# A change to a kernel

A Trainium2 kernel in raw Bass. Each change is traced through the code before it is run; then its result is given, and at the end why.

## The kernel

This version passes the check below. Parts that the changes do not touch are left out, as marked.

~~~python
from contextlib import ExitStack
import numpy as np
import concourse.bass as bass
from concourse import mybir
F32 = mybir.dt.float32
F16 = mybir.dt.float16
I32 = mybir.dt.int32
ALU = mybir.AluOpType
ACT = mybir.ActivationFunctionType
AX = mybir.AxisListType
P = 128
N_NODES = 3125
D = 256
KD = D // P
# ... lines 15 to 17 left out
NP = NT * P
# ... lines 19 to 29 left out
BANKS = 3
# ... lines 31 to 41 left out
SOLID = 12
# ... lines 43 to 49 left out
BANK = 512
# ... lines 51 to 77 left out
        def sem(name):
            self.held.append(self.nc.alloc_semaphore(tag + name))
            return self.held[-1]
# ... lines 81 to 83 left out
def tile_loop(engine, step, n=2, ahead=0, behind=0):
    first = max(1, -(-behind // n))
    whole = (NT - ahead) // n
    for t in range(first * n):
        step(t // n, t % n)
    with engine.Fori(first, whole) as k:
        for b in range(n):
            step(k, b)
    for t in range(whole * n, NT):
        step(t // n, t % n)
def past(t):
    return isinstance(t, int) and t >= NT
def early(t):
    return isinstance(t, int) and t < 0
def rows(t):
    return bass.ds(t * P, P)
def used_rows(t, whole=False):
# ... lines 101 to 109 left out
def build_counts(nc, ins, cst, dr):
    with ExitStack() as ctx:
        sb = lambda n, s, d=F32: ctx.enter_context(nc.sbuf_tensor(n, s, d))
        sem = cst.semaphores.stage("graph_")
        pb = lambda n: ctx.enter_context(nc.psum_tensor(n, [P, BANK], F32))
# ... lines 115 to 133 left out
        key_row, key_place, key_rel, key_node = (sb(f"key_{n}", [P, NWIN], F16) for n in ("row", "place", "rel", "node"))
# ... lines 135 to 145 left out
        node_at, place_at, far_at = sb("node_at", [P, NP // SLOW_N]), sb("place_at", [P, NT // SLOW_S]), sb("far_at", [P, NT // SLOW_S])
        cell_no = sb("cell_no", [P, SLOW_S * SLOW_N], F16)
        ps = [pb(f"ps_counts{i}") for i in range(2 * BANKS)]
# ... lines 149 to 153 left out
        beyond_ready, counted, block_ready, begin_ready = (sem("beyond_ready"), sem("counted"), sem("block_ready"),
                                                           sem("begin_ready"))
# ... lines 156 to 164 left out
        LIMITS = (NBLOCK, NP // SLOW_N, NT // SLOW_S)
# ... lines 166 to 177 left out
        with nc.Block() as block:
            @block.sync
            def _(sp):
# ... lines 181 to 191 left out
                sp.dma_start(dr.x0[N_NODES:NP, :], zeros[0:NP - N_NODES, :]).then_inc(filled, 16)
                sp.wait_ge(filled, 16 * 2)
            @block.gpsimd
            def _(pool):
                iota = lambda out, pattern, base=0, step=0: nc.gpsimd.iota(
                    out, pattern, base=base, channel_multiplier=step, allow_small_or_imprecise_dtypes=True)
                nc.gpsimd.memset(tail[:], TAG + (NOWHERE << 16)).then_inc(padded, 1)
                iota(base[:], [[WIN, NWIN]])
                iota(limit[:], [[WIN * P, WG]], step=WIN)
# ... lines 201 to 203 left out
                nc.gpsimd.affine_select(out=cst.ident[:], in_=cst.ident[:], compare_op=ALU.not_equal, fill=1.0,
                                        base=0, pattern=[[-1, P]], channel_multiplier=1).then_inc(consts, 1)
                iota(row_no[:], [[1, P], [0, SUB]])
                iota(place_no[:], [[1, PLACES], [0, SUB]]).then_inc(consts, 1)
# ... lines 208 to 228 left out
                nc.gpsimd.affine_select(out=pick_degree[:], in_=pick_degree[:], compare_op=ALU.not_equal, fill=1.0,
                                        base=-(REL_ROW + N_REL), pattern=[[0, 1]], channel_multiplier=1)
                iota(edge_no[:].rearrange("p (k r) -> p k r", k=KB), [[BLOCK, KB], [ECOLS, EROWS]], step=1)
                iota(node_at[:], [[SLOW_N, NP // SLOW_N]])
                iota(place_at[:], [[SLOW_S, NT // SLOW_S]])
                iota(cell_no[:], [[1, SLOW_S * SLOW_N]]).then_inc(slow_consts, 1)
                pool.wait_ge(bank_done, ALL_MOVED)
                nc.gpsimd.memset(cst.counts[:, :, STEPS * WSTEP * WIN:NP], 0.0).then_inc(padded, 1)
            @block.vector
            def _(dve):
# ... lines 239 to 263 left out
                for part in (slice(0, 1), slice(1, WG)):
# ... lines 265 to 271 left out
                    nc.vector.scalar_tensor_tensor(begin[:, part], block_no[:, part], float(BLOCK), inside[:, part], ALU.mult, ALU.add)
                    dve.drain()
                    nc.vector.tensor_copy(begin_i[:, part], begin[:, part]).then_inc(begin_ready, 1)
                def unpack(lo, hi, n):
# ... lines 276 to 298 left out
                    nc.vector.scalar_tensor_tensor(key_place[:, lo:hi], s, float(WIN), key_node[:, lo:hi], ALU.mult,
                                                   ALU.add).then_inc(keyed, 1)
                    dve.drain()
                def step(it, b):
                    dve.wait_ge(placed, it + 1)
                    def one_hot(out, numbers, keys, n):
                        mine = keys[:, bass.ds(it * WSTEP, WSTEP)].rearrange("p (a j) -> p a j", a=BANKS)
                        return nc.vector.tensor_tensor(out, numbers[:, 0:n, :].unsqueeze(1).to_broadcast([P, BANKS, n, SUB]),
                                                       mine.unsqueeze(2).to_broadcast([P, BANKS, n, SUB]), ALU.is_equal)
# ... lines 308 to 330 left out
                for i, n in enumerate(LIMITS):
                    last = nc.vector.tensor_scalar(trips_i[:, i:i + 1], trips[:, 0:1], float(n - 1), 1.0, ALU.mult, ALU.add)
# ... lines 333 to 341 left out
                edge, node, tile_no, rel, row, u, low_u, key, node_key, tile_off = (x.bitcast(F32) for x in words_of[0:10])
# ... lines 343 to 348 left out
                def slow_step(block, t, c, k):
# ... lines 350 to 357 left out
                    for to, of in ((node, f_node), (tile_no, f_tile), (rel, f_rel), (row, f_row)):
# ... lines 359 to 361 left out
                    nc.vector.tensor_scalar(low_u, node, -float(WIN), None, ALU.add)
# ... lines 363 to 385 left out
                    nc.vector.scalar_tensor_tensor(key, key, float(SLOW_N), tile_off, ALU.mult, ALU.add)
# ... lines 387 to 392 left out
                    nc.vector.tensor_scalar(is_cell, cell_no[here, :], key, None, ALU.is_equal)
                    nc.vector.tensor_scalar(is_cell_row, cell_no[here, 0:P], row, None, ALU.is_equal)
                    nc.vector.tensor_scalar(is_cell_node, cell_no[here, 0:SLOW_N], node_key, None, ALU.is_equal)
                    nc.vector.tensor_scalar(is_cell_rel[:, 0:N_REL], cell_no[here, 0:N_REL], rel, None, ALU.is_equal).then_inc(slow_hot, 1)
                    dve.wait_ge(slow_done, k + 1)
                    to = cst.counts[:, bass.ds(c * SLOW_S, SLOW_S), bass.ds(t * SLOW_N, SLOW_N)]
                    nc.vector.tensor_tensor(to, ps[0][:, 0:SLOW_S * SLOW_N].rearrange("p (s n) -> p s n", n=SLOW_N), to, ALU.add)
                    dve.drain()
                    to = cst.counts[REST_ROWS, NT - 1, bass.ds(t * SLOW_N, SLOW_N)]
                    nc.vector.tensor_tensor(to, ps[1][REST_ROWS, 0:SLOW_N], to, ALU.add)
                    dve.drain()
                slow_loop(dve, slow_step)
                dve.sem_inc(slow_finished, 1)
# ... lines 406 to 414 left out
            def _(pe):
                pe.sem_inc(bank_done, BANKS * 2)
                pe.sem_inc(placed, 2)
# ... lines 418 to 432 left out
                def step(it, b):
                    pe.wait_ge(hot, it + 1)
                    for a in range(BANKS):
                        bank = ps[b * BANKS + a]
# ... lines 437 to 442 left out
                    for a in range(BANKS):
                        bank = ps[b * BANKS + a]
# ... lines 445 to 474 left out
                def slow_step(block, t, c, k):
                    pe.wait_ge(slow_hot, k + 1)
                    nc.tensor.matmul(ps[0][:, 0:SLOW_S * SLOW_N], is_cell_row, is_cell, start=True, stop=True, skip_group_check=True)
                    nc.tensor.matmul(ps[1][REST_ROWS, 0:SLOW_N], is_cell_rel, is_cell_node, start=True, stop=True,
# ... lines 479 to 487 left out
            def _(act):
                act.dma_start(raw[:, 2], ins["edge_type_16"].rearrange("(p e) -> p e", p=EROWS)).then_inc(edge_loaded, 16)
                nc.scalar.preload_act_table(ACT.Copy)
                act.sem_inc(moved, BANKS * 2)
                def step(it, b):
                    for a in range(BANKS):
                        act.wait_ge(bank_done, (it + 2) * BANKS + a + 1)
                        nc.scalar.copy(cst.counts[:, :, bass.ds((it * BANKS + a) * SUB * WIN, SUB * WIN)].rearrange("p s (j n) -> p s j n", j=SUB),
                                       ps[b * BANKS + a][:, 0:SUB * PLACES].rearrange("p (j s n) -> p s j n", j=SUB, n=WIN)).then_inc(moved, 1)
# ... lines 497 to 519 left out
def project(nc, ins, cst, dr, layer, source, parts, room, stages, earlier, source_stored):
    norm = layer == 0
    sem = cst.semaphores.stage(f"proj{layer}_")
    weights, bias, w_loaded = cst.layer_weights, cst.layer_bias, cst.layer_loaded
    w_count = 16 * LAYER_LOADS * (layer + 1)
    B = 4
# ... lines 526 to 535 left out
    loop = lambda engine, step, ahead=3: tile_loop(engine, step, n=B, ahead=ahead, behind=2)
# ... lines 537 to 543 left out
    def sync(sp):
        def step(k, b):
            t = k * B + b
            if not past(t + B):
                sp.wait_ge(normed if norm else turned, t + 1)
                if source_stored is not None:
                    sp.sem_inc(row_free, 1)
# ... lines 551 to 553 left out
        loop(sp, step, B)
# ... lines 555 to 564 left out
    def tensor(pe):
# ... lines 566 to 568 left out
        def step(k, buf):
            t, b = k * B + buf, buf % 2
            if not past(t + 1):
                turn(pe, t + 1, k + (buf + 1) // B, (buf + 1) % B)
            pe.wait_ge(hT_ready, t + 1)
            if not early(t - 2):
                pe.wait_ge(own_ready, t - 1)
            for ps, lo, done in ((ps_n, D, part_product), (ps_o, 0, product)):
                for c in range(KD):
                    last = nc.tensor.matmul(ps[b][:, 0:D], hT[b][:, c, :], weights[:, c, lo:lo + D],
                                            start=c == 0, stop=c == KD - 1)
                last.then_inc(done, 1)
        loop(pe, step)
    def scalar(act):
# ... lines 583 to 590 left out
        def step(k, buf):
            t, b = k * B + buf, buf % 2
            if not past(t + 1):
                if not early(t - 1):
# ... lines 595 to 599 left out
            if norm and not past(t + 3):
# ... lines 601 to 605 left out
        loop(act, step)
    def vector(dve):
# ... lines 608 to 613 left out
        def step(k, buf):
            t, b = k * B + buf, buf % 2
            if norm and not past(t + 2):
                dve.wait_ge(turned, t + 1)
                apply(t + 2, (buf + 2) % B)
            if norm and not past(t + 3):
                measure(k + (buf + 3) // B, (buf + 3) % B)
            dve.wait_ge(hi_ready, t + 1)
            if not early(t - 2):
# ... lines 623 to 626 left out
            if not early(t - 2):
# ... lines 628 to 640 left out
        loop(dve, step)
    def gpsimd(pool):
# ... lines 643 to 648 left out
        tile_loop(pool, step)
# ... lines 650 to 653 left out
def aggregate(nc, ins, cst, dr, tag, parts, target, room, stages, mine, earlier, following=None, relu=False, residual=None,
              mixture=None, next_layer=None):
    sem = cst.semaphores.stage(tag)
    own, total, out, ps = room.own_in, room.total, room.out, room.ps
# ... lines 658 to 662 left out
        before, inner, xn, xT, stats = room.before, room.inner, room.xn, room.xT, room.stats
# ... lines 664 to 671 left out
    loop = lambda engine, step: tile_loop(engine, step, ahead=2, behind=3 if mixture is not None else 0)
    def sync(sp):
# ... lines 674 to 677 left out
        def store_tokens(u, b):
            sp.wait_ge(normed, u + 1)
            sp.dma_start(dr.tokens[rows(u), :], xn[b][:]).then_inc(tokens_stored[b], 16)
        def step(k, b):
            t = k * 2 + b
            if following is not None and past(t + 2) and not past(t + 1):
# ... lines 684 to 686 left out
            if not past(t + 2):
                load(t + 2, b)
            if mixture is not None and not early(t - 1):
# ... lines 690 to 695 left out
        if mixture is not None:
            sp.dma_start(weights[:], router.rearrange("(k p) e -> p k e", p=P)).then_inc(w_loaded, 16)
            for to, row in ((bias[:], router_bias), (scale, gamma), (shift, beta)):
                sp.dma_start(to, row.partition_broadcast(P)).then_inc(w_loaded, 16)
        for b in range(2):
            sp.wait_ge(mine.stored[b], 16 * uses(b))
        loop(sp, step)
# ... lines 703 to 707 left out
    def tensor(pe):
# ... lines 709 to 721 left out
        def step(k, b):
# ... lines 723 to 725 left out
            if following is not None and past(t + 1):
                following.first_turn(pe)
            for s in range(NT):
                if early(t - 1):
                    pe.wait_ge(mine.lo_ready, s + 1)
                last = nc.tensor.matmul(ps[b][:], cst.counts[:, s, bass.ds(t * P, P)],
                                        parts[:, s, :], start=s == 0, stop=s == NT - 1)
            last.then_inc(summed, 1)
            if mixture is not None:
                if not early(t - 3):
                    score(t - 3, 1 - b)
                if not early(t - 2):
# ... lines 738 to 742 left out
        loop(pe, step)
# ... lines 744 to 748 left out
    def scalar(act):
# ... lines 750 to 752 left out
        def step(k, b):
            t = k * 2 + b
            if not early(t - 2):
# ... lines 756 to 759 left out
        if mixture is not None:
            loop(act, step)
            for u in (NT - 2, NT - 1):
                copy_turned(u, u % 2)
    def vector(dve):
        def token(u, b, stores):
# ... lines 766 to 771 left out
            if not early(u - 2):
# ... lines 773 to 778 left out
        def step(k, b):
# ... lines 780 to 783 left out
            nc.vector.tensor_copy(total[b][:], ps[b][:, 0:D])
            dve.drain()
            nc.vector.scalar_tensor_tensor(total[b][:], ps[b][:, D:2 * D], 1.0 / LO_SCALE, total[b][:],
# ... lines 787 to 802 left out
            if not early(t - 1):
# ... lines 804 to 808 left out
            if not early(t - 3):
# ... lines 810 to 813 left out
        if mixture is not None:
            for b in range(2):
                dve.wait_ge(mine.stored[b], 16 * uses(b))
            dve.sem_inc(logit_ready, 2)
        loop(dve, step)
# ... lines 819 to 825 left out
def run_layers(nc, ins, cst, dr, parts, mixture):
    sources, targets = (dr.x0, dr.h1, dr.h2), (dr.h1, dr.h2, dr.x1)
    with ExitStack() as ctx:
        sb = lambda n, s, d=F32: ctx.enter_context(nc.sbuf_tensor("layer_" + n, s, d))
        pair = lambda n, s, d=F32: [sb(f"{n}{b}", s, d) for b in range(2)]
        bank = lambda n, s: [ctx.enter_context(nc.psum_tensor(f"layer_{n}{b}", s, F32)) for b in range(2)]
        room = Room()
        room.hT, room.rest, room.own, room.small = pair("hT", [P, KD, P]), pair("rest", [P, D]), pair("own", [P, D]), pair("small", [P, 10])
        room.own_in, room.total, room.out = [a[:] for a in pair("own_in", [P, D])], pair("total", [P, D]), pair("out", [P, D])
        room.hn = [a[:] for a in room.total]
        room.before, room.scale, room.shift = cst.layer_rows[0:2], cst.layer_rows[2], cst.layer_rows[3]
# ... lines 837 to 841 left out
        room.ps = bank("ps", [P, 2 * D])
        projects, sums = [Stages() for _ in range(LAYERS)], [Stages() for _ in range(LAYERS)]
        for layer in range(LAYERS):
# ... lines 845 to 847 left out
            aggregate(nc, ins, cst, dr, f"agg{layer}_", parts, targets[layer], room, sums[layer], projects[layer],
# ... lines 849 to 851 left out
        with nc.Block() as block:
            @block.sync
            def _(sp):
# ... lines 855 to 859 left out
            def _(pe):
# ... lines 861 to 865 left out
            def _(act):
# ... lines 867 to 870 left out
            def _(dve):
# ... lines 872 to 875 left out
            def _(pool):
                for layer in range(LAYERS):
                    projects[layer].gpsimd(pool)
def tile_ends(nc, engine, plan, experts):
    _, ends = nc.values_load_multi_w_load_instructions(plan.bounds[0:1, experts, 1:2].rearrange("p e c -> p (e c)"),
                                                       engines=[engine.engine], min_val=1, max_val=plan.most)
    return ends
class Choice:
    def __init__(self, stack, nc, tag, E):
        sb = lambda n, s: stack.enter_context(nc.sbuf_tensor(tag + n, s, F32))
        self.expert_no, self.key = sb("expert_no", [P, NT, E]), sb("key", [P, NT, E])
        self.chosen = sb("chosen", [P, 2, NT, E])
        self.top = [sb(f"top{c}", [P, NT]) for c in range(2)]
        self.least = sb("least", [P, NT])
def number_experts(nc, choice, E):
    return nc.gpsimd.iota(choice.expert_no[:], [[0, NT], [1, E]], base=0, channel_multiplier=0,
                          allow_small_or_imprecise_dtypes=True)
def choose_two(nc, dve, choice, logit, E, part, numbered):
    n = part.stop - part.start
    wide = lambda a: a[:, part].unsqueeze(2).to_broadcast([P, n, E])
    scores, key, expert_no, least = logit[:, part], choice.key[:, part], choice.expert_no[:, part], choice.least[:, part]
    for c in range(2):
        top, chosen = choice.top[c][:, part], choice.chosen[:, c, part]
        nc.vector.tensor_reduce(top, scores, AX.X, ALU.max)
        dve.drain()
        nc.vector.tensor_tensor(key, scores, wide(choice.top[c]), ALU.is_equal)
# ... lines 902 to 908 left out
        nc.vector.tensor_tensor(chosen, key, wide(choice.least), ALU.is_equal)
        dve.drain()
        if c == 0:
            nc.vector.scalar_tensor_tensor(scores, chosen, -3e38, scores, ALU.mult, ALU.add)
            dve.drain()
def route(nc, cst, dr, tag, E, plan, expert_weights, old, choice, logit=None):
    with ExitStack() as ctx:
        sb = lambda n, s, d=F32: ctx.enter_context(nc.sbuf_tensor(tag + n, s, d))
        sem = cst.semaphores.stage(tag)
        pb = lambda n, s: ctx.enter_context(nc.psum_tensor(tag + n, s, F32))
        MT = plan.token.shape[1]
        BITS = P.bit_length() - 1
        HALF = NP // 2
# ... lines 922 to 924 left out
        top, least, key, chosen, expert_no = choice.top, choice.least, choice.key, choice.chosen, choice.expert_no
# ... lines 926 to 937 left out
        number = sb("number", [P, P, NT], F16)
        token_no, token_code = sb("token_no", [P, NT], F16), sb("token_code", [P, NT], F16)
        at_place = [sb(f"at_place{c}", [P, P, NT], F16) for c in range(2)]
        token_at = [sb("token_at0", [P, MT, NT], F16)[:], number[:, 0:MT, :]]
        code, second, empty, free_row = (a[:].rearrange("p t e -> p (t e)")[:, i * MT:(i + 1) * MT]
                                         for a in (key, expert_no) for i in range(2))
        spare_row = sb("spare_row", [P, 1])
        ps_rank, ps_sum = pb("ps_rank", [P, BANK]), pb("ps_sum", [P, BANK])
        ps_token = [pb(f"ps_token{c}", [P, BANK]) for c in range(2)]
        experts_numbered = sem("experts_numbered")
        consts, numbered, minus_ready, running = sem("consts"), sem("numbered"), sem("minus_ready"), sem("running")
        gap_ready, exp_ready, picked, summed, ranked, placed, tokens_known = (
            sem("gap_ready"), sem("exp_ready"), sem("picked"), sem("summed"), sem("ranked"), sem("placed"), sem("tokens_known"))
        token_ready, bounds_ready = sem("token_ready"), sem("bounds_ready")
        with nc.Block(no_gpsimd_drain=True) as block:
            @block.sync
            def _(sp):
# ... lines 955 to 964 left out
            def _(act):
# ... lines 966 to 971 left out
            def _(pe):
# ... lines 973 to 981 left out
                for c in range(2):
                    for i, piece in enumerate(PIECES[c]):
                        pe.wait_ge(placed, c + i + 1)
                        for t in range(piece.start, piece.stop):
                            last = nc.tensor.matmul(ps_token[c][:, 0:MT], at_place[c][:, :, t], token_at[c][:, :, t],
# ... lines 987 to 989 left out
            def _(dve):
                if logit is not None:
                    choose_two(nc, dve, choice, logit, E, slice(0, NT), experts_numbered)
                nc.vector.tensor_tensor(either[:].rearrange("p e t -> p t e"), chosen[:, 0], chosen[:, 1], ALU.add).then_inc(
# ... lines 994 to 1001 left out
                nc.vector.tensor_scalar(tiles_i[:], ps_sum[:, 0:E], float(P - 1), None, ALU.add)
# ... lines 1003 to 1015 left out
                nc.vector.scalar_tensor_tensor(slot.rearrange("p t e -> p e t"), base[:].unsqueeze(2).to_broadcast([P, E, NT]),
                                               float(P), ps_rank[:, 0:NT * E].rearrange("p (e t) -> p e t", t=NT),
                                               ALU.mult, ALU.add)
                dve.drain()
                for c in range(2):
                    nc.vector.tensor_tensor(chosen[:, c], slot, chosen[:, c], ALU.mult)
                dve.drain()
                nc.vector.tensor_reduce(slot_f[:], chosen[:], AX.X, ALU.add)
# ... lines 1024 to 1034 left out
                for c in range(2):
                    for piece in PIECES[c]:
                        to_all = lambda a, n: a[:, piece].unsqueeze(1).to_broadcast([P, n, piece.stop - piece.start])
                        nc.vector.tensor_tensor(at_place[c][:, :, piece], number[:, :, piece], to_all(slot_at[0][:, c], P),
                                                ALU.is_equal)
                        if c > 0:
                            dve.drain()
                        nc.vector.tensor_tensor(token_at[c][:, :, piece], number[:, 0:MT, piece], to_all(slot_at[1][:, c], MT),
                                                ALU.is_equal)
                        dve.drain()
                        nc.vector.tensor_tensor(token_at[c][:, :, piece], token_at[c][:, :, piece], to_all(token_code[:], MT),
# ... lines 1046 to 1053 left out
                nc.vector.tensor_copy(code, ps_token[0][:, 0:MT])
                dve.drain()
                dve.wait_ge(tokens_known, 2)
                nc.vector.tensor_tensor(code, ps_token[1][:, 0:MT], code, ALU.add)
                dve.drain()
# ... lines 1059 to 1071 stand in the diff
                                                                         allow_small_or_imprecise_dtypes=True)
                if logit is not None:
                    number_experts(nc, choice, E).then_inc(experts_numbered, 1)
                nc.gpsimd.memset(ones[:], 1.0)
                nc.gpsimd.memset(first_of[:], 1.0)
                pool.drain()
                nc.gpsimd.memset(first_of[:, :, 0:1], 0.0).then_inc(consts, 1)
# ... lines 1079 to 1085 stand in the diff
                for b in range(2):
                    pool.indirect_dma_start(expert_weights.fetched[:, b, :], None, dr.tokens, bass.IndirectOffsetOnAxis(
                        ap=plan.token[:, b:b + 1], axis=0)).then_inc(expert_weights.fetch_done[b], 16)
def open_experts(ctx, nc, cst, tag, experts, w1, w2, b1, b2, buffers, shelf=()):
    weights = Weights()
    sb = lambda n, s: ctx.enter_context(nc.sbuf_tensor(tag + n, s, F32))
    sem = cst.semaphores.stage(tag)
    homes = list(shelf) + [sb(f"rows{b}", [P, KH * D])[:] for b in range(2 * buffers - len(shelf))]
    weights.up = [homes[2 * b].rearrange("p (k h) -> p k h", k=KD) for b in range(buffers)]
# ... lines 1095 to 1107 left out
def run_experts(nc, cst, dr, tag, weights, function, plan):
    with ExitStack() as ctx:
        sb = lambda n, s, d=F32: ctx.enter_context(nc.sbuf_tensor(tag + n, s, d))
        sem = cst.semaphores.stage(tag)
        pb = lambda n, s: ctx.enter_context(nc.psum_tensor(tag + n, s, F32))
        E, B = weights.experts, weights.buffers
        up, down, w_loaded = weights.up, weights.down, weights.loaded
# ... lines 1115 to 1121 left out
        index, row = (sb(n, [P, 2], I32) for n in ("index", "row"))
        xT = sb("xT", [P, KD, P])
        hT = sb("hT", [P, KH, P])
        y = sb("y", [P, 2, D])
        ps_x, ps_y, ps_b = pb("ps_x", [P, KD, P]), pb("ps_y", [P, BANK]), pb("ps_b", [P, BANK])
        ps_h = [pb(f"ps_h{c}", [P, BANK]) for c in range(KH)]
# ... lines 1128 to 1134 stand in the diff
            for e in range(E):
                step(e, e // B, e % B, ends[e - 1] if e > 0 else 0, ends[e])
        with nc.Block(no_gpsimd_drain=True) as block:
            @block.sync
            def _(sp):
# ... lines 1140 to 1142 left out
                for e in range(E - B):
                    sp.wait_ge(y_ready, plan.ends_sp[e] + 1)
                    load_expert(sp, weights, e + B, e % B)
            @block.gpsimd
            def _(pool):
                last_tile = pool.value_load(plan.last_tile[:], min_val=E - 1, max_val=most)
                pool.sem_inc(y_free, 2)
                def fetch(k, b):
                    pool.wait_ge(fetch_done[b], k * 16 + 16)
                    pool.sem_inc(fetch_ready, 1)
                    pool.wait_ge(index_ready, k * 2 + (b + 1))
                    pool.wait_ge(x_ready, k * 2 + (b + 1))
# ... lines 1155 to 1191 stand in the diff
                nc.tensor.transpose(ps_b[:, 0:E * KH], b1_rows[:], cst.ident[0:E * KH, 0:E * KH]).then_inc(b1_turned, 1)
                def turn(q):
                    pe.wait_ge(x_ready, q + 1)
# ... lines 1195 to 1198 left out
                def step(e, k, b, start, end):
                    with pe.Fori(start, end) as q:
# ... lines 1201 to 1208 left out
                        pe.wait_ge(y_ready, q + 1)
# ... lines 1210 to 1217 left out
            def _(act):
# ... lines 1219 to 1234 left out
            def _(dve):
                dve.sem_inc(y_ready, 1)
# ... lines 1237 to 1244 left out
                def step(e, k, b, start, end):
                    with dve.Fori(start, end) as q:
# ... lines 1247 to 1251 left out
                        dve.wait_ge(y_free, q + 1)
                        nc.vector.tensor_copy(row[:, bass.ds(q % 2, 1)], plan.row[:, bass.ds(q, 1)]).then_inc(row_ready, 1)
                        nc.vector.tensor_tensor(y[:, bass.ds(q % 2, 1), :].rearrange("p a d -> p (a d)"), ps_y[:, 0:D],
                                                b2_all[:, bass.ds(e, 1), :].rearrange("p a d -> p (a d)"),
                                                ALU.add).then_inc(y_ready, 1)
# ... lines 1257 to 1261 left out
                dve.sem_inc(row_ready, 1)
                dve.sem_inc(y_ready, 1)
def relate(nc, ins, cst, dr, plan, parts, w_rows):
    rels = slice(REL_ROW, REL_ROW + N_REL)
    HEAD = 8
    with ExitStack() as ctx:
        tag = "relate_"
        sb = lambda n, s, d=F32: ctx.enter_context(nc.sbuf_tensor(tag + n, s, d))
# ... lines 1270 to 1277 stand in the diff
        ps = [ctx.enter_context(nc.psum_tensor(tag + f"ps{b}", [P, 2 * D], F32)) for b in range(HEAD)]
        got = [sem(f"got{b}") for b in range(B)]
        stored, hn_stored, red_stored = ([sem(f"{n}{b}") for b in range(2)] for n in ("stored", "hn_stored", "red_stored"))
# ... lines 1281 to 1285 left out
        loop = lambda engine, step: tile_loop(engine, step, n=B, ahead=2, behind=2)
# ... lines 1287 to 1294 left out
        with nc.Block() as block:
            @block.sync
            def _(sp):
                def load(t, b):
                    sp.dma_start(x[b], dr.x1[rows(t), :]).then_inc(got[b], 16)
                    sp.dma_start(y[b], dr.both_choices[rows(t)]).then_inc(got[b], 16)
# ... lines 1301 to 1303 left out
                def step(k, b):
# ... lines 1305 to 1307 left out
                    if not past(t + B):
                        load(t + B, b)
                    if not early(t - 1):
# ... lines 1311 to 1316 left out
                tile_loop(sp, step, n=B, ahead=B, behind=2)
                store_normed(NT - 1, NT - 1)
                load_gru_rows(sp, ins, cst, w_rows)
# ... lines 1320 to 1325 left out
            def _(pool):
# ... lines 1327 to 1337 left out
            def _(pe):
                def source(s):
                    for d in range(HEAD):
                        last = nc.tensor.matmul(ps[d][:], cst.counts[:, bass.ds(s, 1), d * P:(d + 1) * P].rearrange("p a d -> p (a d)"),
# ... lines 1342 to 1352 left out
                def step(t, k, b, bank):
# ... lines 1354 to 1356 left out
                    for s in range(NT):
                        last = nc.tensor.matmul(ps[bank][:], cst.counts[:, s, bass.ds(t * P, P)], parts[:, s, :],
# ... lines 1359 to 1362 left out
            def _(act):
# ... lines 1364 to 1373 left out
                def step(k, b):
                    t = k * B + b
                    if not early(t - 1):
                        split(t - 1, b + 1)
                    if not early(t - 2):
# ... lines 1379 to 1381 left out
                loop(act, step)
# ... lines 1383 to 1386 left out
            def _(dve):
                def norm_of(u, use, b):
                    if not early(u - 2):
# ... lines 1390 to 1395 left out
                def remain(u, b):
                    dve.wait_ge(hi_ready, u + 1)
                    if not early(u - 2):
                        dve.wait_ge(lo_ready, u - 1)
                    nc.vector.tensor_tensor(rest[b][:], hn[b][:], tile_of(parts, u)[:, 0:D], ALU.subtract).then_inc(rest_ready, 1)
                def step(k, b):
                    t = k * B + b
                    use, d = buffer(k, b)
                    behind = not early(t - 1)
                    before_use, before_d = buffer(k, b - 1) if b > 0 else buffer(k - 1, B - 1)
                    dve.wait_ge(got[b], k * 32 + 32)
                    nc.vector.scalar_tensor_tensor(mixed[d][:], y[b][:, 0, :], plan.weight[0][:, bass.ds(t, 1)], x[b],
                                                   ALU.mult, ALU.add).then_inc(begun, 1)
                    if behind:
                        inverse_of(t - 1, before_d)
                    if not early(t - 2):
                        dve.wait_ge(stored[d], use * 16)
                    dve.wait_ge(begun, t + 1)
                    nc.vector.scalar_tensor_tensor(out[d][:], y[b][:, 1, :], plan.weight[1][:, bass.ds(t, 1)], mixed[d][:],
                                                   ALU.mult, ALU.add).then_inc(taken, 1)
                    if behind:
# ... lines 1417 to 1420 left out
                    if not early(t - 2):
# ... lines 1422 to 1424 left out
                loop(dve, step)
# ... lines 1426 to 1433 left out
                def keep_sums(t, k, b, bank):
                    dve.wait_ge(summed, t + 1)
                    if early(t - 2):
# ... lines 1437 to 1439 left out
                    nc.vector.tensor_copy(mixed[b][:], ps[bank][:, 0:D])
                    dve.drain()
                    nc.vector.scalar_tensor_tensor(out[b][:], ps[bank][:, D:2 * D], 1.0 / LO_SCALE, mixed[b][:], ALU.mult,
# ... lines 1443 to 1445 left out
def combine(nc, cst, dr, tag, plan, tokens, base, gamma, output):
    with ExitStack() as ctx:
        sb = lambda n, s, d=F32: ctx.enter_context(nc.sbuf_tensor(tag + n, s, d))
        pair = lambda n, s, d=F32: [sb(f"{n}{b}", s, d) for b in range(2)]
# ... lines 1450 to 1456 stand in the diff
        ps = [ctx.enter_context(nc.psum_tensor(tag + f"ps{b}", [P, BANK], F32)) for b in range(B)]
        got = [sem(f"got{b}") for b in range(B)]
        stored = [sem(f"stored{b}") for b in range(B)]
        weights_ready, mixed, var_ready, std_ready = sem("weights_ready"), sem("mixed"), sem("var_ready"), sem("std_ready")
        inverted, centred, ready = sem("inverted"), sem("centred"), sem("ready")
        loop = lambda engine, step: tile_loop(engine, step, n=B, ahead=2, behind=2 * B)
        with nc.Block() as block:
            @block.sync
            def _(sp):
                def load(t, b):
                    sp.dma_start(y[b][:], dr.both_choices[rows(t)]).then_inc(got[b], 16)
                def step(k, b):
                    t = k * B + b
                    sp.wait_ge(mixed, t + 1)
                    if not past(t + B):
                        load(t + B, b)
                    if not early(t - 1):
                        store(t - 1, b - 1)
                def store(u, b):
                    sp.wait_ge(ready, u + 1)
                    if past(u + 1):
                        sp.dma_start(output[u * P:N_NODES, :], out[b % B][0:LAST, :]).then_inc(stored[b % B], 16)
                    else:
                        sp.dma_start(output[rows(u), :], out[b % B][:]).then_inc(stored[b % B], 16)
# ... lines 1481 to 1484 left out
                tile_loop(sp, step, n=B, ahead=B, behind=2)
                store(NT - 1, NT - 1)
# ... lines 1487 to 1489 left out
            def _(pe):
                def step(k, b):
                    t = k * B + b
                    pe.wait_ge(got[b], k * 16 + 16)
                    pe.wait_ge(weights_ready, t + 1)
# ... lines 1495 to 1521 stand in the diff
                    dve.wait_ge(std_ready, u + 1)
                    nc.vector.reciprocal(small[d][:, 9:10], small[d][:, 8:9]).then_inc(inverted, 1)
                def norm_of(u, b):
                    nc.vector.scalar_tensor_tensor(normal[b % 2][:], ps[b][:, 0:D], small[b % 2][:, 6:7], scale[:], ALU.subtract,
                                                   ALU.mult).then_inc(centred, 1)
                def last_of(u, use, b):
                    dve.wait_ge(centred, u + 1)
                    dve.wait_ge(inverted, u + 1)
                    if not early(u - B):
# ... lines 1531 to 1533 left out
                def step(k, b):
                    t = k * B + b
                    d = b % 2
                    behind = not early(t - 1)
                    before_use, before_b = (k, b - 1) if b > 0 else (k - 1, B - 1)
                    dve.wait_ge(mixed, t + 1)
                    nc.vector.bn_stats(small[d][:, 0:6], ps[b][:, 0:D])
                    if behind:
                        if early(t - 2):
# ... lines 1543 to 1547 left out
                    if behind:
                        last_of(t - 1, before_use, before_b)
                loop(dve, step)
# ... lines 1551 to 1554 left out
def load_gru_rows(sp, ins, cst, w_rows):
    for i, n in enumerate(("L1_gnn_w_ih", "L1_gnn_w_hh")):
        sp.dma_start(w_rows[:, i], ins[n].rearrange("(g p) d -> p g d", p=P)).then_inc(cst.gru_rows_loaded, 16)
def gru(nc, ins, cst, dr, w_rows, sums, states, source, result, stats, E, router, router_bias, beta, tokens, logit, choice):
    G = 3 * D
    GC = G // P
    with ExitStack() as ctx:
        sb = lambda n, s, d=F32: ctx.enter_context(nc.sbuf_tensor("gru_" + n, s, d))
        sem = cst.semaphores.stage("gru_")
        pb = lambda n, s: ctx.enter_context(nc.psum_tensor("gru_" + n, s, F32))
        B = 4
# ... lines 1566 to 1568 left out
        x = [[sb(f"x{b}_{i}", [P, D]) for i in range(2)] for b in range(B)]
        before = [sb(f"before{b}", [P, D]) for b in range(B)]
# ... lines 1571 to 1593 left out
        loop = lambda engine, step: tile_loop(engine, step, n=B, ahead=NT - SOLID)
# ... lines 1595 to 1607 left out
        with nc.Block() as block:
            @block.sync
            def _(sp):
# ... lines 1611 to 1626 left out
                loop(sp, step)
                for u in range(NT):
                    sp.wait_ge(kept, u + 1)
                    sp.dma_start(dr.tokens[rows(u), :], tile_of(tokens, u)).then_inc(stored, 16)
                sp.wait_ge(stored, 16 * NT)
            @block.tensor
            def _(pe):
                pe.wait_ge(cst.gru_rows_loaded, 32)
                for n in range(2 * GC):
# ... lines 1636 to 1638 left out
                    for c in range(KD):
                        last = nc.tensor.transpose(w_banks[n % len(w_banks)][:, c * P:(c + 1) * P],
                                                   w_rows[:, i, g, c * P:(c + 1) * P], cst.ident[:])
# ... lines 1642 to 1650 left out
                def step(k, b):
                    t, d = k * B + b, b % 2
                    if not past(t + 1):
# ... lines 1654 to 1666 left out
                def turn_token(u, copied):
# ... lines 1668 to 1670 left out
                    for c in range(KD):
                        last = nc.tensor.transpose(turned_home(u)[:, c, :], tokens[:, u, c * P:(c + 1) * P], cst.ident[:])
# ... lines 1673 to 1694 left out
                loop(pe, step_and_score)
# ... lines 1696 to 1702 left out
            def _(act):
# ... lines 1704 to 1719 left out
                def step(k, b):
                    t, d = k * B + b, b % 2
                    if not past(t + 1):
# ... lines 1723 to 1729 left out
                    if past(t + 1):
# ... lines 1731 to 1743 left out
                loop(act, step)
# ... lines 1745 to 1750 left out
            def _(dve):
# ... lines 1752 to 1769 left out
                def step(k, b):
# ... lines 1771 to 1776 left out
                    dve.sem_inc(pre_ready, 1)
# ... lines 1778 to 1789 left out
                    for i, after in enumerate((PART_A, PART_B)):
                        if t == after:
                            dve.drain()
                            dve.sem_inc(measured, 1)
# ... lines 1794 to 1800 left out
                def norm_token(u):
                    dve.wait_ge(inv_ready, 1 if u < PART_A else 2 if u < PART_B else 3)
                    nc.vector.tensor_scalar(tile_of(tokens, u), tile_of(result, u), stats[:, u, 0:1], inv[:, u:u + 1],
                                            ALU.subtract, ALU.mult).then_inc(kept, 1)
                loop(dve, step)
# ... lines 1806 to 1808 left out
                dve.sem_inc(measured, 1)
# ... lines 1810 to 1815 left out
                for part, scores in zip((slice(0, PART_B), slice(PART_B, NT)), scores_of):
                    dve.wait_ge(scored, part.stop)
                    nc.vector.tensor_tensor(logit[:, part], scores, s_bias[:].unsqueeze(1).to_broadcast(
# ... lines 1819 to 1822 left out
            def _(pool):
# ... lines 1824 to 1828 left out
def four_blocks(nc, ins, out):
    scratch = lambda n, r, c=D: nc.dram_tensor(n, [r, c], F32, kind="Internal").ap()
    dr = Scratch()
    dr.x0, dr.x1, dr.x2 = (scratch(f"x{i}", NP) for i in range(3))
    dr.h1, dr.h2 = scratch("h1", NP), scratch("h2", NP)
# ... lines 1834 to 1840 stand in the diff
        cst.semaphores = Semaphores(nc)
        cst.ident, cst.ones, cst.before = sb("ident", [P, P]), sb("ones", [P, P]), sb("before", [P, P])
        cst.eps = sb("eps", [P, 1])
        w_rows = sb("gru_rows", [P, 2, 3 * KD, D])
        with ExitStack() as graph:
            gb = lambda n, s, d=F32: graph.enter_context(nc.sbuf_tensor(n, s, d))
            cst.counts = gb("counts", [P, NT, NP], F16)
# ... lines 1848 to 1850 left out
            if True:
                cst.layer_weights = w_rows[:, 0, 0:2 * KD, :].rearrange("p (k c) d -> p k (c d)", k=KD)
                cst.layer_bias = w_rows[:, 0, 2 * KD, :]
                cst.layer_rows = [w_rows[:, 1, i, :] for i in range(3 * KD)]
# ... lines 1855 to 1857 left out
                with nc.sbuf_tensor("parts", [P, NT, 2 * D], F16) as parts:
                    run_layers(nc, ins, cst, dr, parts, (E0, ins["L0_ffn_Wr"], ins["L0_ffn_br"], ins["L0_ffn_gamma"],
                                                         ins["L0_ffn_beta"], logit0))
            def plan_for(stack, tag, experts):
                pb = lambda n, s, d=F32: stack.enter_context(nc.sbuf_tensor(tag + n, s, d))
# ... lines 1863 to 1867 left out
                plan.token, plan.row = (pb(n, [P, max_tiles(experts) + 6], I32) for n in ("token", "row"))
                return plan
            with ExitStack() as mix:
                plan = plan_for(mix, "mix0_", E0)
                old = cst.semaphores.hand_over()
                with ExitStack() as matrices:
                    weights = open_experts(matrices, nc, cst, "experts0_", E0, ins["L0_ffn_W1"], ins["L0_ffn_W2"],
                                           ins["L0_ffn_b1"], ins["L0_ffn_b2"], 2, shelf=[
                                               w_rows[:].rearrange("p i c d -> p (i c d)")[:, i * KH * D:(i + 1) * KH * D]
# ... lines 1877 to 1881 left out
                with nc.sbuf_tensor("parts_rel", [P, NT, 2 * D], F16) as parts:
                    relate(nc, ins, cst, dr, plan, parts, w_rows)
        E1 = ins["L1_ffn_gate_w"].shape[1]
        x3, stats3 = sb("x3", [P, NT, D]), sb("x3_stats", [P, NT, 2])
        with ExitStack() as mix:
            plan = plan_for(mix, "mix1_", E1)
            tokens = mix.enter_context(nc.sbuf_tensor("tokens1", [P, NT, D], F32))
            logit1 = mix.enter_context(nc.sbuf_tensor("logit1", [P, NT, E1], F32))
            choice = Choice(mix, nc, "choice1_", E1)
            gru(nc, ins, cst, dr, w_rows, dr.red, dr.hn, dr.x2, x3, stats3, E1, ins["L1_ffn_gate_w"], ins["L1_ffn_gate_b"],
                ins["L1_ffn_beta"], tokens, logit1, choice)
# ... lines 1893 to 1896 left out
            combine(nc, cst, dr, "combine1_", plan, tokens=tokens, base=x3, gamma=ins["L1_ffn_gamma"], output=out)
# ... lines 1898 to 1912 left out
~~~

## The check

Each version is built for the chip and then run in the instruction-level simulator with its race detector on. The run must end, and the outputs must be finite and agree with the reference within bounds. A version can fail by a data race, a semaphore race, a deadlock, NaN or inf, wrong values, a read of memory that it has not written, or a refusal by the build. The simulator fills memory that was never written with NaN and refuses most reads of bytes that still belong to an earlier tile.

## Change 1, to the kernel above

~~~diff
--- before.py
+++ after.py
@@ -1059,13 +1059,13 @@
                 nc.vector.tensor_scalar(empty, code, 0.0, float(HALF), ALU.is_le, ALU.add)
                 dve.drain()
                 nc.vector.scalar_tensor_tensor(plan.token[:], code, -1.0, empty, ALU.add, ALU.add).then_inc(token_ready, 1)
-                nc.vector.tensor_scalar(second, ps_token[1][:, 0:MT], 0.0, float(NP), ALU.not_equal, ALU.mult)
+                nc.vector.tensor_scalar(second, ps_token[1][:, 0:MT], 0.0, -2.0, ALU.not_equal, ALU.add)
                 nc.vector.tensor_scalar(free_row, code, 0.0, spare_row[:, 0:1], ALU.is_equal, ALU.mult)
                 dve.drain()
                 nc.vector.tensor_tensor(second, second, free_row, ALU.add)
                 nc.vector.tensor_tensor(code, code, empty, ALU.add)
                 dve.drain()
-                nc.vector.scalar_tensor_tensor(plan.row[:], code, -1.0, second, ALU.add, ALU.add)
+                nc.vector.scalar_tensor_tensor(plan.row[:], code, 2.0, second, ALU.mult, ALU.add)
             @block.gpsimd
             def _(pool):
                 iota = lambda out, pattern, step, base=0: nc.gpsimd.iota(out, pattern, base=base, channel_multiplier=step,
@@ -1079,7 +1079,7 @@
                 nc.gpsimd.tensor_tensor(not_before[:], cst.before[:], cst.ones[:], ALU.subtract).then_inc(minus_ready, 1)
                 pool.drain()
                 iota(token_no[:], [[P, NT]], 1, -HALF)
-                iota(spare_row[:], [[0, 1]], 1, 2 * NP - HALF)
+                iota(spare_row[:], [[0, 1]], 1, 2 * NP - 2 * HALF)
                 iota(number[:], [[1, P], [0, NT]], 0).then_inc(numbered, 1)
                 cst.semaphores.clear_behind(old)
                 pool.wait_ge(token_ready, 1)
@@ -1128,7 +1128,7 @@
         b1_turned = sem("b1_turned")
         x_turned, xT_ready = sem("x_turned"), sem("xT_ready")
         h_ready, hT_ready, y_product, y_ready = sem("h_ready"), sem("hT_ready"), sem("y_product"), sem("y_ready")
-        y_stored, y_free = sem("y_stored"), sem("y_free")
+        y_stored, y_free = [sem(f"y_stored{b}") for b in range(2)], sem("y_free")
         row_ready, store_begun = sem("row_ready"), sem("store_begun")
         most = max_tiles(E)
         def expert_loop(step, ends):
@@ -1155,37 +1155,38 @@
                     pool.sem_inc(fetch_begun, 1)
                     pool.indirect_dma_start(fetched[:, b, :], None, dr.tokens, bass.IndirectOffsetOnAxis(
                         ap=index[:, b:b + 1], axis=0)).then_inc(fetch_done[b], 16)
-                def store(k, b, free_one=True):
-                    if free_one:
-                        pool.wait_ge(y_stored, k * 32 + b * 16)
-                        pool.sem_inc(y_free, 1)
+                def store(k, b):
                     pool.wait_ge(row_ready, k * 2 + (b + 1))
                     pool.wait_ge(y_ready, k * 2 + (b + 2))
-                    store_one(b)
-                def store_one(b):
                     pool.sem_inc(store_begun, 1)
                     pool.indirect_dma_start(dr.chosen, bass.IndirectOffsetOnAxis(ap=row[:, b:b + 1], axis=0), y[:, b, :],
-                                            None).then_inc(y_stored, 16)
+                                            None).then_inc(y_stored[b], 16)
+                def free_other(k, b):
+                    pool.wait_ge(y_stored[1 - b], k * 16 + b * 16)
+                    pool.sem_inc(y_free, 1)
                 for b in range(2):
                     fetch(0, b)
                 for b in range(2):
                     fetch(1, b)
-                    store(0, b, free_one=b > 0)
+                    store(0, b)
+                    if b > 0:
+                        free_other(0, b)
                 last = nc.s_assert_within(last_tile // 2, (E - 1) // 2, most // 2,
                                           skip_runtime_bounds_check_because="an expert has a tile")
                 with pool.Fori(2, last + 1) as k:
                     for b in range(2):
                         fetch(k, b)
                         store(k - 1, b)
+                        free_other(k - 1, b)
                 for b in range(2):
                     pool.wait_ge(fetch_done[b], last * 16 + 32)
                     pool.sem_inc(fetch_ready, 1)
-                    pool.wait_ge(y_stored, last * 32 + b * 16)
-                    pool.sem_inc(y_free, 1)
-                    pool.wait_ge(row_ready, last * 2 + (b + 1))
-                    pool.wait_ge(y_ready, last * 2 + (b + 2))
-                    store_one(b)
-                pool.wait_ge(y_stored, last * 32 + 32)
+                for b in range(2):
+                    store(last, b)
+                    if b == 0:
+                        free_other(last, b)
+                for b in range(2):
+                    pool.wait_ge(y_stored[b], last * 16 + 16)
             @block.tensor
             def _(pe):
                 pe.wait_ge(b1_loaded, 16)
@@ -1270,8 +1271,8 @@
         pair = lambda n, s, d=F32: [sb(f"{n}{b}", s, d) for b in range(2)]
         sem = cst.semaphores.stage(tag)
         B = 4
-        y = [w_rows[:, 0:2, b, :] for b in range(B)]
-        x = [w_rows[:, b // 2, B + b % 2, :] for b in range(B)]
+        y = [w_rows[:, b // 3, b % 3 * 2:b % 3 * 2 + 2, :] for b in range(B)]
+        x = [w_rows[:, 1, 2 + b, :] for b in range(B)]
         mixed, out, small = pair("mixed", [P, D]), pair("out", [P, D]), pair("small", [P, 10])
         hn, rest = pair("hn", [P, D]), pair("rest", [P, D])
         vectors = sb("vectors", [P, D])
@@ -1450,7 +1451,7 @@
         sem = cst.semaphores.stage(tag)
         B = 4
         y = [sb(f"y{b}", [P, 2, D]) for b in range(B)]
-        weigh = [pair(f"weigh{c}_", [P, P]) for c in range(2)]
+        weigh = [[sb(f"weigh{c}_{b}", [P, P]) for b in range(B)] for c in range(2)]
         out = [sb(f"out{b}", [P, D]) for b in range(B)]
         small, normal = pair("small", [P, 10]), pair("normal", [P, D])
         scale, w_loaded = sb("gamma", [P, D]), sem("w_loaded")
@@ -1495,27 +1496,27 @@
                     if not early(t - B):
                         pe.wait_ge(centred, t - (B - 1))
                     for c in range(2):
-                        nc.tensor.matmul(ps[b][:, 0:D], weigh[c][b % 2][:], y[b][:, c, :], start=c == 0, stop=False)
+                        nc.tensor.matmul(ps[b][:, 0:D], weigh[c][b][:], y[b][:, c, :], start=c == 0, stop=False)
                     nc.tensor.matmul(ps[b][:, 0:D], cst.ident[:], tile_of(tokens, t), start=False, stop=True).then_inc(mixed, 1)
                 loop(pe, step)
             @block.scalar
             def _(act):
                 nc.scalar.preload_act_table(ACT.Sqrt)
                 def spread_weights(t, b):
-                    if not early(t - 2):
-                        act.wait_ge(mixed, t - 1)
+                    if not early(t - B):
+                        act.wait_ge(mixed, t - (B - 1))
                     nc.scalar.activation(weigh[0][b][:], cst.ident[:], ACT.Copy, scale=plan.weight[0][:, bass.ds(t, 1)])
                     nc.scalar.activation(weigh[1][b][:], cst.ident[:], ACT.Copy,
                                          scale=plan.weight[1][:, bass.ds(t, 1)]).then_inc(weights_ready, 1)
                 def step(k, b):
                     t = k * B + b
-                    if not past(t + 2):
-                        spread_weights(t + 2, b % 2)
+                    if not past(t + 3):
+                        spread_weights(t + 3, (b + 3) % B)
                     act.wait_ge(var_ready, t + 1)
                     norm_root(nc, cst, small[b % 2]).then_inc(std_ready, 1)
-                for t in range(2):
+                for t in range(3):
                     spread_weights(t, t)
-                loop(act, step)
+                tile_loop(act, step, n=B, ahead=3, behind=B)
             @block.vector
             def _(dve):
                 def inverse_of(u, d):
@@ -1834,7 +1835,7 @@
     dr.own, dr.hn, dr.red = scratch("own", NP), scratch("hn", NP), scratch("red", NP)
     dr.packed = nc.dram_tensor("packed", [N_EDGES + 2 * P, 1], I32, kind="Internal").ap()
     dr.tokens, dr.chosen = scratch("tokens", NP), scratch("chosen", 2 * NP + P)
-    dr.both_choices = dr.chosen[0:2 * NP, :].rearrange("(c n) d -> n c d", c=2)
+    dr.both_choices = dr.chosen[0:2 * NP, :].rearrange("(n c) d -> n c d", c=2)
     with ExitStack() as ctx:
         sb = lambda n, s, d=F32: ctx.enter_context(nc.sbuf_tensor(n, s, d))
         cst = Resident()
~~~

### Trace

1. The hunks in order.
   - `route`, DVE: `second` becomes `(x != 0) - 2`, and `plan.row` becomes `2*code + second`.
   - `route`, Pool: the `spare_row` base becomes `2*NP - 2*HALF`.
   - `run_experts`: `y_stored` becomes two semaphores.
   - `run_experts`, Pool: the store is issued before the free. The free waits on the other buffer. The tail is regrouped.
   - `relate`: `y` and `x` are laid out anew inside `w_rows`.
   - `combine`: `weigh` grows to four buffers per choice, and ACT runs three tiles ahead.
   - `four_blocks`: `both_choices` is viewed as `(n c)` instead of `(c n)`.

2. Row arithmetic. With N_NODES=3125, NT=25, NP=3200 and HALF=1600. `plan.token = code - 1 + empty`, with `empty = (code <= 0) + 1600`, is unchanged. So `code + empty` equals token+1 for a filled slot and 1601 for an empty one (code 0).
   - Filled first choice: `second` = -2, so the row is 2(token+1)-2 = 2·token.
   - Filled second choice: `second` = -1, so the row is 2·token+1. The largest is 2·3199+1 = 6399.
   - Empty slot of partition p: 3202 - 2 + (6400-3200+p) = 6400+p, inside the 6528 rows of `dr.chosen`.
   - These are small integers in fp32, hence exact. `tensor_scalar` with `not_equal, add` still reads one PSUM operand, which is legal on VectorE. `free_row` is formed before the `drain`, and `second` is read after it.

3. The view. `dr.chosen[0:6400].rearrange("(n c) d -> n c d", c=2)` makes [n, c] row 2n+c, matching step 2. `both_choices[rows(t)]` stays [128, 2, 256], so `relate` and `combine` both receive the shape they had. Is any padded node's row left unwritten? The bijection over (token, choice) is the same as before, only permuted.

4. Frees in `run_experts`. `y_free` starts at 2, and DVE's tile q waits `y_free >= q+1`.
   - First trips: store 0, store 1, then `free_other(0,1)` waits `y_stored[0] >= 16` and makes `y_free` 3. Tile 2 may write buffer 0, whose store 0 is done.
   - k=2 in the `Fori`: store(1,0) is tile 2, then `free_other(1,0)` waits `y_stored[1] >= 16` (tile 1 done) and makes `y_free` 4. Tile 3 takes buffer 1. Then store tile 3 and wait `y_stored[0] >= 32`, which is tiles 0 and 2.
   - General: after store q, store q-2+1 = q-1 is complete before tile q+1 is allowed. The `row` column has the same parity and the same protection.

5. Can Pool deadlock now that the free follows the store? Store q waits `y_ready >= q+2`. DVE gives that after tile q, because of its initial `sem_inc(y_ready, 1)`. Tile q needs `y_free >= q+1`, and after store q-1 it is exactly 2+(q-1). At the `fetch` ahead of each store, the number of frees already given equals the old one, so `x_ready` and `index_ready` see no tighter condition.

6. The tail. Frees total 1 + 2(last-1) + 1 = 2·last, so `y_free` ends at 2·last+2. The largest possible tile, 2·last+1, needs exactly that. For an even last tile the extra `dve.sem_inc(row_ready, 1)` and `dve.sem_inc(y_ready, 1)` let store(last,1) through. It repeats tile 2·last-1 with the same rows and data, after `free_other(last, 0)` waited `y_stored[1] >= last*16`, so its own first copy has landed. Both `fetch_ready` increments come earlier than before, each still behind its own `fetch_done[b]` wait.

7. Counting on the semaphores. Could two DMAs in flight fill one count? The Trainium skill's DMA page warns that two in flight on one semaphore can satisfy a wait too early. Here buffer b's next store follows a wait for its full previous count, for example `y_stored[1] >= k*16` before store(k,1). One DMA per semaphore is in flight, and the last two waits want `last*16 + 16` each.

8. The stores' destinations. Formerly store q waited for all q earlier stores. Now store q and store q-1 may both be in flight towards `dr.chosen`, and that page says nothing orders DMAs across engines. Real rows are unique per (token, choice), hence disjoint. Spare rows 6400+p are shared by all tiles. Only an expert's last tile has empty slots, if slots fill in rank order as `slot = base*P + rank` indicates. Two neighbouring tiles collide only if an expert after the first has a single, partly empty tile, following a partly empty one. `NT * E` must fit in the 512-column `ps_rank`, so E is at most 20 and 6400 choices average at least 320 per expert, about three tiles. A collision therefore needs a markedly starved expert. The values there are never read, since the view stops at 6400. The gating data and E are not printed. This stays an open data race on skewed routing, or if the detector counts an indirect store as the whole tensor.

9. `relate` layout in `w_rows` [P, 2, 6, D]. y0..y2 take half 0, rows 0:2, 2:4, 4:6. y3 takes half 1, rows 0:2. x0..x3 take half 1, rows 2, 3, 4, 5. These are twelve distinct rows, the same set as before. `load_gru_rows` still comes after `store_normed(NT - 1, NT - 1)` and overwrites the same whole region, so its ordering does not depend on the inner layout.

10. `combine` buffers. ACT writes tiles 0, 1, 2 into buffers 0, 1, 2 without a wait. Step 0 writes tile 3 to buffer 3 (`early(-1)`). Step 1 writes tile 4 to buffer 0 after `mixed >= 1`, that is, tile 0's matmuls. With `n=4, ahead=3, behind=4`: first=1, whole=(25-3)//4=5. The `Fori` covers t=4..19, and spreads 7..22 wait `mixed >= t`. Tail steps 20 and 21 spread 23 and 24, and 22..24 skip. PE reads `weigh[c][b]` with b = t%4, which agrees with `(b + 3) % B`.

11. Could the longer lead starve `combine`? ACT's step t waits `mixed >= t` before the root, which is weaker than the old `mixed >= t+1`. PE's tile t was given its weights at ACT step t-3. DVE's `bn_stats` needs `mixed` only, so the circle does not close. The growth is 4·128·4 = 2048 bytes per partition, after `counts` has been released.

12. Weighing. Arithmetic, layout, counts and loops all close. The riskiest new access is the pair of overlapping indirect stores into `dr.chosen`. Buffer reuse is closed by `pool.wait_ge(y_stored[1 - b], k * 16 + b * 16)`, and real rows are closed by `2*token + c` being unique. Spare rows are not closed for starved experts. The forecast is a pass, with a data race as the main alternative.

Verdict before the run: it passes the check (chance of passing: 66 in 100).

### Result

The version failed with a data race.

~~~text
RaceCondition: Single-core race (core 0)
WRITE(chosen) without proper synchronization with prior op WRITE(chosen) that updates experts1_y_stored0 to 16, but this WRITE only waited on experts1_y_stored0 >= 0 since its last clear or decrement (1 increments before that are not counted). Both are SDMA packets (numbered per (queue, engine) ring, over the whole run, in the order their producers registered them): prior is packet #126 on SWDGE queue 0 (qPoolDynamic) engine 0; current is packet #128 on SWDGE queue 0 (qPoolDynamic) engine 0: same ring (engine 0), but no packet from #126 up to (not including) #128 carries DMB or WB, and a bit o [cut]
Prior Instruction I-11147 :  PL DMACopy out=[dt.float32@chosen_set:[[256, 6528], [1, 256]]] in=[dt.float32@experts1_y_set:[[512, 128], [1, 256]], dt.int32@experts1_row_set:[[2, 128], [1, 1]], R[Pool_last_index_11145]] queue=qPoolDynamic mode=Copy oob_is_err=True cce_op=AluOpType.bypass single_packet=False ant_dge_precooked=False  update:S[experts1_y_stored0]+=16
Current Instruction I-11161 :  PL DMACopy out=[dt.float32@chosen_set:[[256, 6528], [1, 256]]] in=[dt.float32@experts1_y_set+256:[[512, 128], [1, 256]], dt.int32@experts1_row_set+1:[[2, 128], [1, 1]], R[Pool_last_index_11159]] queue=qPoolDynamic mode=Copy oob_is_err=True cce_op=AluOpType.bypass single_packet=False ant_dge_precooked=False  update:S[experts1_y_stored1]+=16
~~~

## Trying a fix

Step 8 names this fault. Prior I-11147 writes `chosen` from buffer 0 and raises `experts1_y_stored0` to 16; current I-11161 writes from buffer 1 after waiting only for 0. Their shared spare rows `6400+p` likely collide. Successive tiles need different spare rows. The message is cut after "a bit o".

~~~diff
--- before.py
+++ after.py
@@ -942,5 +942,5 @@
         code, second, empty, free_row = (a[:].rearrange("p t e -> p (t e)")[:, i * MT:(i + 1) * MT]
                                          for a in (key, expert_no) for i in range(2))
-        spare_row = sb("spare_row", [P, 1])
+        spare_row = sb("spare_row", [P, 2])
         ps_rank, ps_sum = pb("ps_rank", [P, BANK]), pb("ps_sum", [P, BANK])
         ps_token = [pb(f"ps_token{c}", [P, BANK]) for c in range(2)]
@@ -1061,5 +1061,11 @@
                 nc.vector.scalar_tensor_tensor(plan.token[:], code, -1.0, empty, ALU.add, ALU.add).then_inc(token_ready, 1)
                 nc.vector.tensor_scalar(second, ps_token[1][:, 0:MT], 0.0, -2.0, ALU.not_equal, ALU.add)
-                nc.vector.tensor_scalar(free_row, code, 0.0, spare_row[:, 0:1], ALU.is_equal, ALU.mult)
+                pairs = MT // 2
+                in_pairs = lambda a: a[:, 0:2 * pairs].rearrange("p (m c) -> p m c", c=2)
+                nc.vector.scalar_tensor_tensor(in_pairs(free_row), in_pairs(code), 0.0,
+                                               spare_row[:].unsqueeze(1).to_broadcast([P, pairs, 2]), ALU.is_equal, ALU.mult)
+                if MT % 2:
+                    nc.vector.tensor_scalar(free_row[:, MT - 1:MT], code[:, MT - 1:MT], 0.0, spare_row[:, 0:1],
+                                            ALU.is_equal, ALU.mult)
                 dve.drain()
                 nc.vector.tensor_tensor(second, second, free_row, ALU.add)
@@ -1080,5 +1086,5 @@
                 pool.drain()
                 iota(token_no[:], [[P, NT]], 1, -HALF)
-                iota(spare_row[:], [[0, 1]], 1, 2 * NP - 2 * HALF)
+                iota(spare_row[:], [[P, 2]], 1, 2 * NP - 2 * HALF)
                 iota(number[:], [[1, P], [0, NT]], 0).then_inc(numbered, 1)
                 cst.semaphores.clear_behind(old)
@@ -1835,5 +1841,5 @@
     dr.own, dr.hn, dr.red = scratch("own", NP), scratch("hn", NP), scratch("red", NP)
     dr.packed = nc.dram_tensor("packed", [N_EDGES + 2 * P, 1], I32, kind="Internal").ap()
-    dr.tokens, dr.chosen = scratch("tokens", NP), scratch("chosen", 2 * NP + P)
+    dr.tokens, dr.chosen = scratch("tokens", NP), scratch("chosen", 2 * NP + 2 * P)
     dr.both_choices = dr.chosen[0:2 * NP, :].rearrange("(n c) d -> n c d", c=2)
     with ExitStack() as ctx:
~~~

Even tiles now spill to rows 6400 to 6527 and odd tiles to 6528 to 6655, inside the enlarged `chosen`. `free_other` waits for store q-2 before store q, so only tiles of opposite parity overlap in flight, the repeated last store included. SBUF grows by 4 bytes per partition. The risks are the paired access pattern, and a detector that compares more than the selected rows, though `experts0_` raised no complaint. Chance of passing: 82 in 100.

The patched version passed the check.

The run confirms that distinct rows for neighbouring tiles remove the race; the patched version was not run on a chip. It cures the fault and adds no order: the two stores still overlap, and nothing of the change is given up. The cost is a second `spare_row` column and P more rows of `chosen`. MT is not printed, so the `if MT % 2` branch may never have been built. No hunk was tested alone.

## Why change 1 failed

The deciding rule comes from the message and the Trainium skill's DMA page alike: one ring does not order two DMAs' writes. Before the change, `pool.wait_ge(y_stored, k * 32 + b * 16)` preceded each store after the first and let only one be in flight, so a spare row shared by all tiles was safe. On a chip the order would indeed be undefined, but `dr.both_choices` stops at row 6400, so the printed code never reads those bytes.

The trace in hindsight. Step 8 reached the exact pair and left it open, but played it down: "A collision therefore needs a markedly starved expert." It took an average of at least 320 choices per expert as evidence against an expert with fewer than 128. Nothing printed balances the routing, and an average bounds no single expert. "The values there are never read" is sound about the outputs, but the check fails on such an unordered pair of writes, read or not.

The new code has store(0,0), `fetch(1, 1)` and store(0,1) with no wait on either `y_stored` between them. Together with one `spare_row` column for all tiles, that showed an unguarded overlap; only the routing, not printed, decided whether it was met.

Step 12 ranked this hole as an alternative to a pass. Step 8's other doubt, that the detector might count the whole tensor, is refuted by the patched version, whose neighbouring stores may still be in flight together, on different rows. The recounted numbers in steps 2, 4, 5 and 6 hold. Step 6 has a harmless slip: "Both `fetch_ready` increments come earlier than before" is true only of the second, which now precedes the store of tile 2·last. The first already opened the tail.

To carry over. When a change lets two indirect stores be in flight that a wait used to serialise, list every row both can name, dump rows for empty slots included. A shared row that is never read still makes two unordered writes for the race detector, and average loads do not exclude it.
